# A change to a kernel

A Trainium2 kernel in raw Bass. Each change is traced through the code before it is run; then its result is given, and at the end why.

## The inputs

The reference program's inputs, by name, type and shape:

~~~text
x: float32 [2, 2048, 512]
cond_1024: float32 [2, 512]
L0_cond_W1: float32 [512, 512]
L0_cond_b1: float32 [512]
L0_cond_W2: float32 [512, 512]
L0_cond_b2: float32 [512]
L1_cond_W_z: float32 [512, 512]
L1_cond_U_z: float32 [512, 512]
L1_cond_C_z: float32 [512, 512]
L1_cond_b_z: float32 [512]
L1_cond_W_r: float32 [512, 512]
L1_cond_U_r: float32 [512, 512]
L1_cond_C_r: float32 [512, 512]
L1_cond_b_r: float32 [512]
L1_cond_W: float32 [512, 512]
L1_cond_U: float32 [512, 512]
L1_cond_C: float32 [512, 512]
L1_cond_b: float32 [512]
~~~

## The kernel

This version passes the check below.

~~~python
from contextlib import ExitStack
import concourse.bass as bass
from concourse import mybir
ALU = mybir.AluOpType
ACT = mybir.ActivationFunctionType
F32 = mybir.dt.float32
F16 = mybir.dt.float16
I32 = mybir.dt.int32
AX_X = mybir.AxisListType.X
RMAX = bass.bass_isa.ReduceOp.max
P = 128
R, Z, H = 0, 1, 2
H_SCALE = 2.0 ** 13
EXP_MASK = 0x7F800000
def gru_kernel(nc, x, cond, W1, b1, W2, b2, W_z, U_z, C_z, b_z, W_r, U_r, C_r, b_r, W, U, C, b, out):
    B, T, D = x.shape
    K = D // P
    S = K * B
    HC = K // 2
    HS = S // 2
    TB = P // B
    NB = T // TB
    G = 3
    GM = G * K
    UN = K
    PARTS, ADDENDS = 2, 3
    PLAIN = TB // UN - 1 - GM
    assert UN == K and PLAIN > 0
    with ExitStack() as ctx:
        def sb(name, shape, dt=F32):
            return ctx.enter_context(nc.sbuf_tensor(name, shape, dt))
        def psum(name):
            return ctx.enter_context(nc.psum_tensor(name, [P, 512], F32))
        ident = sb("ident", [P, P])
        w_in = sb("w_in", [P, GM, K, P])
        w_stage = sb("w_stage", [P, K, P])
        u_raw = sb("u_raw", [P, G, K, D])
        u_part = sb("u_part", [P, G, PARTS, K, D], F16)
        c_in = sb("c_in", [P, G, K, D])
        mlp_w = sb("mlp_w", [P, 2, K, D])
        mlp_wT = sb("mlp_wT", [P, 2, K, D])
        condT = sb("condT", [P, K, B])
        bias_in = sb("bias_in", [P, 5, K])
        mlp_pre = sb("mlp_pre", [P, 2, S])
        mlp_tanh = sb("mlp_tanh", [P, 2, S])
        mlp_sig = sb("mlp_sig", [P, 2, S])
        hidden = sb("hidden", [P, S])
        gate2 = sb("gate2", [P, S])
        v_raw = sb("v_raw", [P, G, S])
        v_bias = sb("v_bias", [P, GM, B])
        u_max = sb("u_max", [P, G])
        u_all = sb("u_all", [P, G])
        u_lim = sb("u_lim", [P, G])
        u_pow = sb("u_pow", [P, G])
        u_inv = sb("u_inv", [P, G])
        u_scale = sb("u_scale", [P, G])
        pre_scale = sb("pre_scale", [P, G])
        tanh_scale = sb("tanh_scale", [P, G])
        x_tok = sb("x_tok", [P, D])
        y_next = sb("y_next", [P, S, TB])
        y_cur = sb("y_cur", [P, S, TB])
        xp = sb("xp", [P, GM, 2 * TB, B])
        hist = sb("hist", [P, 2 * TB, S])
        oT = sb("oT", [P, S, TB])
        o_tok = sb("o_tok", [P, D])
        h_cur = sb("h_cur", [P, S])
        h_part = sb("h_part", [P, K, PARTS, B], F16)
        rh = sb("rh", [P, S])
        rh_part = sb("rh_part", [P, K, PARTS, B], F16)
        h_neg = sb("h_neg", [P, S])
        th_z = sb("th_z", [P, S])
        keep = sb("keep", [P, S])
        zn = sb("zn", [P, S])
        ps_z, ps_x, ps_o, ps_p = (psum(f"ps_{n}") for n in ("z", "x", "o", "p"))
        pair_r, pair_h = (ctx.enter_context(nc.psum_tensor(f"pair_{n}", [P, 2, 512], F32)) for n in "rh")
        ps_r, ps_h = ([pair[:, hf, :] for hf in range(2)] for pair in (pair_r, pair_h))
        SUM, TANH = 64, 96
        def cols(bank, m0, m1):
            return bank[:, ADDENDS * B * m0:ADDENDS * B * m1].rearrange("p (m a b) -> p m a b", a=ADDENDS, b=B)
        names = ("ld_misc ld_mlp ld_u ld_c ld_w ident_zero ident_ok "
                 "mlp_tr mlp_ev mlp1_mm mlp1_pre mlp1_th mlp1_sig mlp1_h mlp2_mm mlp2_pre mlp2_th mlp2_sig gate_ok "
                 "v_mm v_raw_ok v_ok umax_ok uall_ok upow scale_ok uhi u_ok w_ok "
                 "x_in x_tr y_ok y_copied proj0_mm proj0_ok wst_in proj_mm proj_ok o_sum o_tr o_ev out_st "
                 "seed0 h0_ready r0_mm r1_mm z_mm h0_mm h1_mm r0_sum r1_sum z_sum h0_sum h1_sum r0_th r1_th z_th h0_th h1_th "
                 "rh32_0 rh32_1 rh0 rh1 zn0 zn1 hn0 hn1 hs0 hs1 copied")
        s = {n: ctx.enter_context(nc.semaphore("s_" + n)) for n in names.split()}
        block = ctx.enter_context(nc.Block())
        chunked = lambda w: w.rearrange("(c p) n -> p c n", p=P)
        kb = lambda a: a.rearrange("p (k b) -> p k b", b=B)
        UG, WG, CG = (U_r, U_z, U), (W_r, W_z, W), (C_r, C_z, C)
        half = (slice(0, HS), slice(HS, S))
        BYTES = 16 * B
        @block.sync
        def _(sp):
            for k in range(K):
                sp.dma_start(condT[:, k, :], cond[:, k * P:(k + 1) * P].rearrange("b p -> p b"),
                             allow_slow_non_contiguous=True).then_inc(s["ld_misc"], 16)
            for n, v in enumerate((b1, b2, b_r, b_z, b)):
                sp.dma_start(bias_in[:, n, :], v.rearrange("(c p) -> p c", p=P),
                             allow_slow_non_contiguous=True).then_inc(s["ld_misc"], 16)
            for n, w in enumerate(UG):
                sp.dma_start(u_raw[:, n], chunked(w)).then_inc(s["ld_u"], 16)
            for n, w in enumerate((W1, W2)):
                sp.dma_start(mlp_w[:, n], chunked(w)).then_inc(s["ld_mlp"], 16)
            for n, w in enumerate(WG):
                for m in range(K):
                    sp.dma_start(w_in[:, n * K + m], chunked(w)[:, :, m * P:(m + 1) * P]).then_inc(s["ld_w"], 16)
            for n, w in enumerate(CG):
                sp.dma_start(c_in[:, n], chunked(w)).then_inc(s["ld_c"], 16)
            xb = [x[bb].rearrange("(n t) d -> n t d", t=TB) for bb in range(B)]
            ob = [out[bb].rearrange("(n t) d -> n t d", t=TB) for bb in range(B)]
            def load_x(n):
                for bb in range(B):
                    sp.dma_start(x_tok[bb * TB:(bb + 1) * TB, :], xb[bb][n]).then_inc(s["x_in"], 16)
            def store_out(n):
                for bb in range(B):
                    sp.dma_start(ob[bb][n], o_tok[bb * TB:(bb + 1) * TB, :]).then_inc(s["out_st"], 16)
            load_x(0)
            sp.wait_ge(s["x_tr"], 1)
            load_x(1)
            sp.wait_ge(s["w_ok"], G)
            with sp.Fori(0, NB) as n:
                sp.wait_ge(s["x_tr"], sp.snap(n + 2))
                load_x(sp.snap((n + 2) % NB))
                sp.wait_ge(s["o_ev"], sp.snap(n + 1))
                store_out(sp.snap((n + (NB - 1)) % NB))
                with sp.Fori(0, GM) as i:
                    sp.wait_ge(s["proj_mm"], sp.snap(n * GM + i + 1))
                    sp.dma_start(w_stage[:, :, :], w_in[:, i]).then_inc(s["wst_in"], 16)
            sp.wait_ge(s["o_ev"], NB + 1)
            store_out(NB - 1)
            sp.wait_ge(s["x_in"], BYTES * (NB + 2))
            sp.wait_ge(s["out_st"], BYTES * (NB + 2))
        @block.gpsimd
        def _(pool):
            nc.gpsimd.memset(ident[:, :], 0.0).then_inc(s["ident_zero"], 1)
            pool.wait_ge(s["ident_zero"], 1)
            nc.gpsimd.affine_select(out=ident[:, :], in_=ident[:, :], compare_op=ALU.not_equal, fill=1.0,
                                    base=0, pattern=[[-1, P]], channel_multiplier=1).then_inc(s["ident_ok"], 1)
            pool.wait_ge(s["umax_ok"], G)
            nc.gpsimd.partition_all_reduce(u_all[:, :], u_max[:, :], P, RMAX).then_inc(s["uall_ok"], 1)
        @block.tensor
        def _(pe):
            pe.wait_ge(s["ident_ok"], 1)
            def transpose_block(bank, src):
                for c in range(K):
                    last = nc.tensor.transpose(bank[:, c * P:(c + 1) * P], src(c), ident[:, :])
                return last
            pe.wait_ge(s["ld_mlp"], 32)
            for n in range(2):
                for ki in range(K):
                    i = n * K + ki
                    if i >= 2:
                        pe.wait_ge(s["mlp_ev"], i - 1)
                    transpose_block((ps_x, ps_p)[i % 2],
                                    lambda c: mlp_w[:, n, c, ki * P:(ki + 1) * P]).then_inc(s["mlp_tr"], 1)
            pe.wait_ge(s["ld_misc"], 16 * (5 + K))
            pe.wait_ge(s["mlp_ev"], 2 * K)
            def small_product(bank, col, weight, rhs):
                for m in range(K):
                    for k in range(K):
                        last = nc.tensor.matmul(bank[:, col + m * B:col + (m + 1) * B], weight[:, k, m * P:(m + 1) * P],
                                                rhs[:, k, :], start=(k == 0), stop=(k == K - 1))
                return last
            small_product(ps_o, 0, mlp_wT[:, 0], condT).then_inc(s["mlp1_mm"], 1)
            pe.wait_ge(s["mlp1_h"], 1)
            small_product(ps_o, 0, mlp_wT[:, 1], kb(hidden[:, :])).then_inc(s["mlp2_mm"], 1)
            pe.wait_ge(s["x_in"], BYTES)
            transpose_block(ps_x, lambda c: x_tok[:, c * P:(c + 1) * P]).then_inc(s["x_tr"], 1)
            pe.wait_ge(s["ld_c"], 16 * G)
            for g in range(G):
                last = small_product(ps_p, g * S, c_in[:, g], condT)
            last.then_inc(s["v_mm"], 1)
            def projection(bank, col, weight, k):
                return nc.tensor.matmul(bank[:, col:col + P], weight[:, k, :],
                                        y_next[:, k * B:(k + 1) * B, :].rearrange("p b t -> p (b t)"),
                                        start=(k == 0), stop=(k == K - 1))
            pe.wait_ge(s["w_ok"], G)
            pe.wait_ge(s["y_ok"], 1)
            pe.wait_ge(s["v_raw_ok"], 1)
            pe.wait_ge(s["gate_ok"], 1)
            for g, bank in enumerate((ps_x, ps_o, ps_p)):
                for m in range(K):
                    for k in range(K):
                        last = projection(bank, m * P, w_in[:, g * K + m], k)
                last.then_inc(s["proj0_mm"], 1)
            pe.wait_ge(s["u_ok"], G)
            pe.wait_ge(s["seed0"], G)
            pe.wait_ge(s["h0_ready"], 1)
            def tile_product(bank, m, g, gm, k, parts, first):
                for part in range(PARTS):
                    last = nc.tensor.matmul(cols(bank, m, m + 1)[:, 0, 0:PARTS, :].rearrange("p a b -> p (a b)"),
                                            u_part[:, g, part, k, gm * P:(gm + 1) * P],
                                            parts[:, k, :, :].rearrange("p a b -> p (a b)"),
                                            start=first and part == 0, stop=False, skip_group_check=True)
                return last
            def steps(t0, proj=None, turn=None):
                for u in range(UN):
                    t1 = pe.snap(t0 + (u + 1))
                    for kh in range(2):
                        pe.wait_ge(s[f"hs{kh}"], t1)
                        for mh in range(2):
                            for m in range(HC):
                                for k in range(kh * HC, (kh + 1) * HC):
                                    last = tile_product(ps_r[mh], m, R, mh * HC + m, k, h_part, k == 0 and m == 0)
                            if kh == 1:
                                last.then_inc(s[f"r{mh}_mm"], 1)
                    for m in range(K):
                        for k in range(K):
                            last = tile_product(ps_z, m, Z, m, k, h_part, k == 0 and m == 0)
                    last.then_inc(s["z_mm"], 1)
                    for mh in range(2):
                        for kh in range(2):
                            if mh == 0:
                                pe.wait_ge(s[f"rh{kh}"], t1)
                            for m in range(HC):
                                for k in range(kh * HC, (kh + 1) * HC):
                                    last = tile_product(ps_h[mh], m, H, mh * HC + m, k, rh_part, k == 0 and m == 0)
                        last.then_inc(s[f"h{mh}_mm"], 1)
                    for k in ((0,), (1,), (2, 3), ())[u] if proj is not None else ():
                        if k == 0:
                            pe.wait_ge(s["wst_in"], proj[0])
                            pe.wait_ge(s["y_ok"], proj[1])
                        last = projection(ps_p, 0, w_stage, k)
                        if k == K - 1:
                            last.then_inc(s["proj_mm"], 1)
                    if turn is not None and u == 0:
                        pe.wait_ge(s["x_in"], turn[0])
                        transpose_block(ps_x, lambda c: x_tok[:, c * P:(c + 1) * P]).then_inc(s["x_tr"], 1)
                    if turn is not None and u == 1:
                        put_out(turn[1])
            def put_out(nb):
                pe.wait_ge(s["o_sum"], nb)
                transpose_block(ps_o, lambda c: oT[:, c * B:(c + 1) * B, :].rearrange("p b t -> p (b t)"))\
                    .then_inc(s["o_tr"], 1)
            with pe.Fori(0, NB) as n:
                nb = pe.snap(n + 1)
                steps(pe.snap(n * TB), turn=(pe.snap(n * BYTES + 2 * BYTES), nb))
                y_count = pe.snap(n + 2)
                with pe.Fori(0, GM) as i:
                    steps(pe.snap(n * TB + i * UN + UN), proj=(pe.snap((n * GM + i + 1) * 16), y_count))
                with pe.Fori(0, PLAIN) as i:
                    steps(pe.snap(n * TB + i * UN + (1 + GM) * UN))
            put_out(NB + 1)
        @block.scalar
        def _(act):
            A = nc.scalar.activation
            act.sem_inc(s["out_st"], BYTES)
            for n, nm in enumerate(("mlp1", "mlp2")):
                act.wait_ge(s[nm + "_pre"], 1)
                A(mlp_tanh[:, n, :], mlp_pre[:, n, :], ACT.Tanh, scale=0.5).then_inc(s[nm + "_th"], 1)
            act.wait_ge(s["scale_ok"], 1)
            for g in range(G):
                A(u_part[:, g, 0], u_raw[:, g], ACT.Copy, scale=u_scale[:, g:g + 1]).then_inc(s["uhi"], 1)
            def seed(banks, g, at):
                src = xp[:, g * K:(g + 1) * K, at, :]
                if g == Z:
                    return A(cols(banks, 0, K)[:, :, ADDENDS - 1, :], src, ACT.Copy)
                to = banks[:, :, 0:ADDENDS * HS].rearrange("p h (m a b) -> p h m a b", a=ADDENDS, b=B)
                return A(to[:, :, :, ADDENDS - 1, :], src.rearrange("p (h m) b -> p h m b", h=2), ACT.Copy)
            act.wait_ge(s["proj0_ok"], 2 * G)
            for g, banks in ((R, pair_r), (Z, ps_z), (H, pair_h)):
                seed(banks, g, 0).then_inc(s["seed0"], 1)
            scale_reg = [act.alloc_register(f"tanh_scale_{g}") for g in range(G)]
            for g in range(G):
                act.reg_load(scale_reg[g], tanh_scale[0:1, g:g + 1].bitcast(I32))
            def tanh(to, bank, g, n, wait, t1, done):
                act.wait_ge(s[wait], t1)
                A(to, bank[:, SUM:SUM + n], ACT.Tanh, scale=scale_reg[g]).then_inc(s[done], 1)
            def steps(t0, ring, turn=None):
                for u in range(UN):
                    t1 = act.snap(t0 + (u + 1))
                    nxt = act.snap(ring + (u + 1) if u < UN - 1 else (ring + UN) % (2 * TB))
                    for hf in range(2):
                        tanh(ps_r[hf][:, TANH:TANH + HS], ps_r[hf], R, HS, f"r{hf}_sum", t1, f"r{hf}_th")
                    tanh(th_z[:, :], ps_z, Z, S, "z_sum", t1, "z_th")
                    seed(pair_r, R, nxt)
                    seed(ps_z, Z, nxt)
                    for hf in range(2):
                        tanh(ps_h[hf][:, TANH:TANH + HS], ps_h[hf], H, HS, f"h{hf}_sum", t1, f"h{hf}_th")
                    act.wait_ge(s["hn1"], t1)
                    seed(pair_h, H, nxt)
                    A(h_neg[:, :], h_cur[:, :], ACT.Copy, scale=-0.5)
                    A(hist[:, ring + u, :], h_cur[:, :], ACT.Copy).then_inc(s["copied"], 1)
                    if turn is not None and u == 1:
                        act.wait_ge(s["o_sum"], turn)
                        A(y_cur[:, :, :], y_next[:, :, :], ACT.Copy).then_inc(s["y_copied"], 1)
                    if turn is not None and u == 2:
                        put_out(turn)
            def put_out(nb):
                act.wait_ge(s["o_tr"], nb)
                act.wait_ge(s["out_st"], nb * BYTES if isinstance(nb, int) else act.snap(nb * BYTES))
                A(o_tok[:, :], ps_o[:, :], ACT.Copy).then_inc(s["o_ev"], 1)
            with act.Fori(0, NB) as n:
                steps(act.snap(n * TB), act.snap((n % 2) * TB), act.snap(n + 1))
                with act.Fori(0, TB // UN - 1) as i:
                    steps(act.snap(n * TB + i * UN + UN), act.snap((n % 2) * TB + i * UN + UN))
            put_out(NB + 1)
        @block.vector
        def _(dve):
            V = nc.vector
            dve.wait_ge(s["ld_u"], 16 * G)
            for g in range(G):
                V.tensor_reduce(u_max[:, g:g + 1], u_raw[:, g].rearrange("p k n -> p (k n)"), AX_X, ALU.max,
                                apply_absolute_value=True).then_inc(s["umax_ok"], 1)
            dve.wait_ge(s["uall_ok"], 1)
            V.tensor_scalar(u_lim[:, :], u_all[:, :], 1e-20, 1e20, ALU.max, ALU.min).then_inc(s["upow"], 1)
            dve.wait_ge(s["upow"], 1)
            V.tensor_scalar(u_pow[:, :].bitcast(I32), u_lim[:, :].bitcast(I32), EXP_MASK, None,
                            ALU.bitwise_and).then_inc(s["upow"], 1)
            dve.wait_ge(s["upow"], 2)
            V.tensor_scalar(u_inv[:, :].bitcast(I32), u_pow[:, :].bitcast(I32), EXP_MASK, None,
                            ALU.bitwise_xor).then_inc(s["upow"], 1)
            for g in range(G):
                V.tensor_scalar(tanh_scale[:, g:g + 1], u_pow[:, g:g + 1], 2.0 ** -28, None, ALU.mult)
            dve.wait_ge(s["upow"], 3)
            for g in range(G):
                V.tensor_scalar(pre_scale[:, g:g + 1], u_inv[:, g:g + 1], 2.0 ** (27 if g == H else 26), None, ALU.mult)
            V.tensor_scalar(u_scale[:, :], u_inv[:, :], 2.0 ** 13, None, ALU.mult).then_inc(s["scale_ok"], 1)
            dve.wait_ge(s["ld_w"], 16 * GM)
            dve.wait_ge(s["scale_ok"], 1)
            for g in range(G):
                wg = w_in[:, g * K:(g + 1) * K].rearrange("p m k n -> p (m k n)")
                V.tensor_scalar(wg, wg, pre_scale[:, g:g + 1], None, ALU.mult).then_inc(s["w_ok"], 1)
            for i in range(2 * K):
                dve.wait_ge(s["mlp_tr"], i + 1)
                V.tensor_copy(mlp_wT[:, i // K, i % K, :], (ps_x, ps_p)[i % 2][:, :]).then_inc(s["mlp_ev"], 1)
            dve.wait_ge(s["ld_misc"], 16 * (5 + K))
            def bcast(v):
                return v.unsqueeze(2).broadcast_to([P, K, B])
            for n, nm in enumerate(("mlp1", "mlp2")):
                dve.wait_ge(s[nm + "_mm"], 1)
                V.tensor_tensor(kb(mlp_pre[:, n, :]), kb(ps_o[:, 0:S]), bcast(bias_in[:, n, :]),
                                ALU.add).then_inc(s[nm + "_pre"], 1)
                dve.wait_ge(s[nm + "_th"], 1)
                V.tensor_scalar(mlp_sig[:, n, :], mlp_tanh[:, n, :], 0.5, 0.5, ALU.mult, ALU.add).then_inc(s[nm + "_sig"], 1)
                dve.wait_ge(s[nm + "_sig"], 1)
                if n == 0:
                    dve.wait_ge(s["mlp1_pre"], 1)
                    V.tensor_tensor(hidden[:, :], mlp_pre[:, 0, :], mlp_sig[:, 0, :], ALU.mult).then_inc(s["mlp1_h"], 1)
                else:
                    V.tensor_scalar(gate2[:, :], mlp_sig[:, 1, :], 2.0, None, ALU.add).then_inc(s["gate_ok"], 1)
            dve.wait_ge(s["gate_ok"], 1)
            def make_y(nb):
                dve.wait_ge(s["x_tr"], nb)
                V.tensor_tensor(y_next[:, :, :], ps_x[:, :].rearrange("p (c t) -> p c t", t=TB),
                                gate2[:, :].unsqueeze(2).broadcast_to([P, S, TB]), ALU.mult).then_inc(s["y_ok"], 1)
            make_y(1)
            dve.wait_ge(s["v_mm"], 1)
            for g in range(G):
                last = V.tensor_tensor(kb(v_raw[:, g, :]), kb(ps_p[:, g * S:(g + 1) * S]), bcast(bias_in[:, 2 + g, :]), ALU.add)
            last.then_inc(s["v_raw_ok"], 1)
            dve.wait_ge(s["v_raw_ok"], 1)
            for g in range(G):
                last = V.tensor_scalar(v_bias[:, g * K:(g + 1) * K, :], kb(v_raw[:, g, :]), pre_scale[:, g:g + 1], None, ALU.mult)
            last.then_inc(s["v_ok"], 1)
            for g in range(G):
                dve.wait_ge(s["uhi"], g + 1)
                flat = lambda a: a.rearrange("p k n -> p (k n)")
                V.scalar_tensor_tensor(flat(u_part[:, g, 1]), flat(u_raw[:, g]), u_scale[:, g:g + 1],
                                       flat(u_part[:, g, 0]), ALU.mult, ALU.subtract).then_inc(s["u_ok"], 1)
            dve.wait_ge(s["v_ok"], 1)
            for g, bank in enumerate((ps_x, ps_o, ps_p)):
                dve.wait_ge(s["proj0_mm"], g + 1)
                src = bank[:, :].rearrange("p (m b t) -> p m t b", b=B, t=TB)
                for bb in range(B):
                    V.tensor_tensor(xp[:, g * K:(g + 1) * K, 0:TB, bb], src[:, :, :, bb],
                                    v_bias[:, g * K:(g + 1) * K, bb:bb + 1].broadcast_to([P, K, TB]),
                                    ALU.add).then_inc(s["proj0_ok"], 1)
            V.memset(h_cur[:, :], 0.0)
            V.memset(h_neg[:, :], 0.0)
            V.memset(hist[:, TB:2 * TB, :], 0.0)
            V.memset(y_cur[:, :, :], 0.0)
            V.memset(h_part[:, 0:HC], 0.0).then_inc(s["hs0"], 1)
            V.memset(h_part[:, HC:K], 0.0).then_inc(s["hs1"], 1)
            V.memset(xp[:, :, TB:2 * TB, :], 0.0).then_inc(s["h0_ready"], 1)
            dve.wait_ge(s["h0_ready"], 1)
            dve.sem_inc(s["proj_mm"], 1)
            def total(bank, m, done):
                return V.tensor_reduce(bank[:, SUM:SUM + m * B].rearrange("p (m b) -> p m b", b=B),
                                       cols(bank, 0, m).rearrange("p m a b -> p m b a"), AX_X, ALU.add).then_inc(s[done], 1)
            def step(t1):
                kc = (slice(0, HC), slice(HC, K))
                def gated_high(hf):
                    dve.wait_ge(s[f"r{hf}_th"], t1)
                    V.scalar_tensor_tensor(rh_part[:, kc[hf], 0, :], kb(ps_r[hf][:, TANH:TANH + HS]), 1.0,
                                           kb(h_cur[:, half[hf]]), ALU.add, ALU.mult)
                def gated_full(hf):
                    V.scalar_tensor_tensor(rh[:, half[hf]], ps_r[hf][:, TANH:TANH + HS], 1.0, h_cur[:, half[hf]],
                                           ALU.add, ALU.mult).then_inc(s[f"rh32_{hf}"], 1)
                def gated_low(hf):
                    dve.wait_ge(s[f"rh32_{hf}"], t1)
                    V.tensor_tensor(rh_part[:, kc[hf], 1, :], kb(rh[:, half[hf]]), rh_part[:, kc[hf], 0, :],
                                    ALU.subtract).then_inc(s[f"rh{hf}"], 1)
                for hf in range(2):
                    dve.wait_ge(s[f"r{hf}_mm"], t1)
                    total(ps_r[hf], HC, f"r{hf}_sum")
                gated_high(0)
                gated_full(0)
                gated_high(1)
                gated_low(0)
                gated_full(1)
                gated_low(1)
                dve.wait_ge(s["z_mm"], t1)
                total(ps_z, K, "z_sum")
                dve.wait_ge(s["z_th"], t1)
                V.scalar_tensor_tensor(keep[:, :], th_z[:, :], 1.0, h_neg[:, :], ALU.subtract, ALU.mult)
                def take_new(hf):
                    dve.wait_ge(s[f"h{hf}_th"], t1)
                    V.scalar_tensor_tensor(zn[:, half[hf]], th_z[:, half[hf]], 1.0, ps_h[hf][:, TANH:TANH + HS],
                                           ALU.add, ALU.mult).then_inc(s[f"zn{hf}"], 1)
                def new_state(hf):
                    dve.wait_ge(s[f"zn{hf}"], t1)
                    c = half[hf]
                    V.scalar_tensor_tensor(h_part[:, kc[hf], 0, :], kb(zn[:, c]), H_SCALE / 2, kb(keep[:, c]), ALU.mult, ALU.add)
                    V.scalar_tensor_tensor(h_cur[:, c], zn[:, c], H_SCALE / 2, keep[:, c],
                                           ALU.mult, ALU.add).then_inc(s[f"hn{hf}"], 1)
                def low_part(hf):
                    dve.wait_ge(s[f"hn{hf}"], t1)
                    V.tensor_tensor(h_part[:, kc[hf], 1, :], kb(h_cur[:, half[hf]]), h_part[:, kc[hf], 0, :],
                                    ALU.subtract).then_inc(s[f"hs{hf}"], 1)
                dve.wait_ge(s["h0_mm"], t1)
                total(ps_h[0], HC, "h0_sum")
                take_new(0)
                dve.wait_ge(s["h1_mm"], t1)
                total(ps_h[1], HC, "h1_sum")
                new_state(0)
                take_new(1)
                low_part(0)
                new_state(1)
                low_part(1)
            def store_projection(count, i, ring):
                dve.wait_ge(s["proj_mm"], count)
                V.tensor_tensor(xp[:, i, bass.ds(ring, TB), :].rearrange("p t b -> p b t"),
                                ps_p[:, 0:P].rearrange("p (b t) -> p b t", t=TB),
                                v_bias[:, i, :].unsqueeze(2).broadcast_to([P, B, TB]), ALU.add).then_inc(s["proj_ok"], 1)
            def make_out(ring):
                V.scalar_tensor_tensor(oT[:, :, :], hist[:, bass.ds(ring, TB), :].rearrange("p t c -> p c t"), 1.0 / H_SCALE,
                                       y_cur[:, :, :], ALU.mult, ALU.add).then_inc(s["o_sum"], 1)
            def steps(t0, proj=None, turn=None):
                for u in range(UN):
                    step(dve.snap(t0 + (u + 1)))
                    if proj is not None and u == 2:
                        store_projection(*proj)
                    if turn is not None and u == 0:
                        make_out(turn[0])
                    if turn is not None and u == 2:
                        dve.wait_ge(s["y_copied"], turn[1])
                        make_y(turn[2])
            with dve.Fori(0, NB) as n:
                other = dve.snap(((n + 1) % 2) * TB)
                steps(dve.snap(n * TB), turn=(other, dve.snap(n + 1), dve.snap(n + 2)))
                with dve.Fori(0, GM) as i:
                    steps(dve.snap(n * TB + i * UN + UN), proj=(dve.snap(n * GM + i + 2), i, other))
                with dve.Fori(0, PLAIN) as i:
                    steps(dve.snap(n * TB + i * UN + (1 + GM) * UN))
            dve.wait_ge(s["copied"], T)
            make_out((NB - 1) % 2 * TB)
_INS = ["x", "cond_1024", "L0_cond_W1", "L0_cond_b1", "L0_cond_W2", "L0_cond_b2",
        "L1_cond_W_z", "L1_cond_U_z", "L1_cond_C_z", "L1_cond_b_z",
        "L1_cond_W_r", "L1_cond_U_r", "L1_cond_C_r", "L1_cond_b_r",
        "L1_cond_W", "L1_cond_U", "L1_cond_C", "L1_cond_b"]
def kernel(**inputs):
    import numpy as _np
    import concourse.bacc as _bacc
    from concourse import mybir as _mybir
    from concourse.bass_utils import run_bass_kernel_spmd as _run
    nc = _bacc.Bacc("TRN2", target_bir_lowering=False, num_devices=1)
    arrays, args = {}, []
    for name in _INS:
        a = _np.ascontiguousarray(inputs[name])
        arrays[f"in_{name}"] = a
        args.append(nc.dram_tensor(f"in_{name}", a.shape, _mybir.dt.from_np(a.dtype), kind="ExternalInput").ap())
    shape = inputs["x"].shape
    args.append(nc.dram_tensor("out_dram", shape, _mybir.dt.float32, kind="ExternalOutput").ap())
    gru_kernel(nc, *args)
    r = _run(nc, [arrays], core_ids=[0])
    return r.results[0]["out_dram"]
~~~

## The check

Each version is built for the chip and then run in the instruction-level simulator with its race detector on. The run must end, and the outputs must be finite and agree with the reference within bounds. A version can fail by a data race, a semaphore race, a deadlock, NaN or inf, wrong values, a read of memory that it has not written, or a refusal by the build. The simulator fills memory that was never written with NaN and refuses most reads of bytes that still belong to an earlier tile.

## Change 1, to the kernel above

~~~diff
--- before.py
+++ after.py
@@ -23,7 +23,9 @@
     G = 3
     GM = G * K
     UN = K
-    PARTS, ADDENDS = 2, 3
+    PARTS = 2
+    ADDENDS = (2 * PARTS + 1, 2 * PARTS + 1, PARTS + 1)
+    KEEP, NEW = 0, PARTS
     PLAIN = TB // UN - 1 - GM
     assert UN == K and PLAIN > 0
     with ExitStack() as ctx:
@@ -64,25 +66,27 @@
         oT = sb("oT", [P, S, TB])
         o_tok = sb("o_tok", [P, D])
         h_cur = sb("h_cur", [P, S])
-        h_part = sb("h_part", [P, K, PARTS, B], F16)
+        h_part = sb("h_part", [P, K, 2 * PARTS, B], F16)
         rh = sb("rh", [P, S])
         rh_part = sb("rh_part", [P, K, PARTS, B], F16)
         h_neg = sb("h_neg", [P, S])
         th_z = sb("th_z", [P, S])
         keep = sb("keep", [P, S])
+        z_mul = sb("z_mul", [P, S])
         zn = sb("zn", [P, S])
         ps_z, ps_x, ps_o, ps_p = (psum(f"ps_{n}") for n in ("z", "x", "o", "p"))
         pair_r, pair_h = (ctx.enter_context(nc.psum_tensor(f"pair_{n}", [P, 2, 512], F32)) for n in "rh")
         ps_r, ps_h = ([pair[:, hf, :] for hf in range(2)] for pair in (pair_r, pair_h))
         SUM, TANH = 64, 96
-        def cols(bank, m0, m1):
-            return bank[:, ADDENDS * B * m0:ADDENDS * B * m1].rearrange("p (m a b) -> p m a b", a=ADDENDS, b=B)
+        def cols(bank, g, m0, m1):
+            a = ADDENDS[g]
+            return bank[:, a * B * m0:a * B * m1].rearrange("p (m a b) -> p m a b", a=a, b=B)
         names = ("ld_misc ld_mlp ld_u ld_c ld_w ident_zero ident_ok "
                  "mlp_tr mlp_ev mlp1_mm mlp1_pre mlp1_th mlp1_sig mlp1_h mlp2_mm mlp2_pre mlp2_th mlp2_sig gate_ok "
                  "v_mm v_raw_ok v_ok umax_ok uall_ok upow scale_ok uhi u_ok w_ok "
                  "x_in x_tr y_ok y_copied proj0_mm proj0_ok wst_in proj_mm proj_ok o_sum o_tr o_ev out_st "
                  "seed0 h0_ready r0_mm r1_mm z_mm h0_mm h1_mm r0_sum r1_sum z_sum h0_sum h1_sum r0_th r1_th z_th h0_th h1_th "
-                 "rh32_0 rh32_1 rh0 rh1 zn0 zn1 hn0 hn1 hs0 hs1 copied")
+                 "rh32_0 rh32_1 rh0 rh1 keep_ok zn0 zn1 h_ok hs0 hs1 copied")
         s = {n: ctx.enter_context(nc.semaphore("s_" + n)) for n in names.split()}
         block = ctx.enter_context(nc.Block())
         chunked = lambda w: w.rearrange("(c p) n -> p c n", p=P)
@@ -189,7 +193,7 @@
             pe.wait_ge(s["h0_ready"], 1)
             def tile_product(bank, m, g, gm, k, parts, first):
                 for part in range(PARTS):
-                    last = nc.tensor.matmul(cols(bank, m, m + 1)[:, 0, 0:PARTS, :].rearrange("p a b -> p (a b)"),
+                    last = nc.tensor.matmul(cols(bank, g, m, m + 1)[:, 0, 0:ADDENDS[g] - 1, :].rearrange("p a b -> p (a b)"),
                                             u_part[:, g, part, k, gm * P:(gm + 1) * P],
                                             parts[:, k, :, :].rearrange("p a b -> p (a b)"),
                                             start=first and part == 0, stop=False, skip_group_check=True)
@@ -255,9 +259,10 @@
             def seed(banks, g, at):
                 src = xp[:, g * K:(g + 1) * K, at, :]
                 if g == Z:
-                    return A(cols(banks, 0, K)[:, :, ADDENDS - 1, :], src, ACT.Copy)
-                to = banks[:, :, 0:ADDENDS * HS].rearrange("p h (m a b) -> p h m a b", a=ADDENDS, b=B)
-                return A(to[:, :, :, ADDENDS - 1, :], src.rearrange("p (h m) b -> p h m b", h=2), ACT.Copy)
+                    return A(cols(banks, Z, 0, K)[:, :, ADDENDS[Z] - 1, :], src, ACT.Copy)
+                a = ADDENDS[g]
+                to = banks[:, :, 0:a * HS].rearrange("p h (m a b) -> p h m a b", a=a, b=B)
+                return A(to[:, :, :, a - 1, :], src.rearrange("p (h m) b -> p h m b", h=2), ACT.Copy)
             act.wait_ge(s["proj0_ok"], 2 * G)
             for g, banks in ((R, pair_r), (Z, ps_z), (H, pair_h)):
                 seed(banks, g, 0).then_inc(s["seed0"], 1)
@@ -276,9 +281,11 @@
                     tanh(th_z[:, :], ps_z, Z, S, "z_sum", t1, "z_th")
                     seed(pair_r, R, nxt)
                     seed(ps_z, Z, nxt)
+                    act.wait_ge(s["z_th"], t1)
+                    A(z_mul[:, :], th_z[:, :], ACT.Copy, scale=H_SCALE / 2, bias=H_SCALE / 2)
                     for hf in range(2):
                         tanh(ps_h[hf][:, TANH:TANH + HS], ps_h[hf], H, HS, f"h{hf}_sum", t1, f"h{hf}_th")
-                    act.wait_ge(s["hn1"], t1)
+                    act.wait_ge(s["h_ok"], t1)
                     seed(pair_h, H, nxt)
                     A(h_neg[:, :], h_cur[:, :], ACT.Copy, scale=-0.5)
                     A(hist[:, ring + u, :], h_cur[:, :], ACT.Copy).then_inc(s["copied"], 1)
@@ -376,9 +383,9 @@
             V.memset(xp[:, :, TB:2 * TB, :], 0.0).then_inc(s["h0_ready"], 1)
             dve.wait_ge(s["h0_ready"], 1)
             dve.sem_inc(s["proj_mm"], 1)
-            def total(bank, m, done):
+            def total(bank, g, m, done):
                 return V.tensor_reduce(bank[:, SUM:SUM + m * B].rearrange("p (m b) -> p m b", b=B),
-                                       cols(bank, 0, m).rearrange("p m a b -> p m b a"), AX_X, ALU.add).then_inc(s[done], 1)
+                                       cols(bank, g, 0, m).rearrange("p m a b -> p m b a"), AX_X, ALU.add).then_inc(s[done], 1)
             def step(t1):
                 kc = (slice(0, HC), slice(HC, K))
                 def gated_high(hf):
@@ -394,7 +401,7 @@
                                     ALU.subtract).then_inc(s[f"rh{hf}"], 1)
                 for hf in range(2):
                     dve.wait_ge(s[f"r{hf}_mm"], t1)
-                    total(ps_r[hf], HC, f"r{hf}_sum")
+                    total(ps_r[hf], R, HC, f"r{hf}_sum")
                 gated_high(0)
                 gated_full(0)
                 gated_high(1)
@@ -402,33 +409,32 @@
                 gated_full(1)
                 gated_low(1)
                 dve.wait_ge(s["z_mm"], t1)
-                total(ps_z, K, "z_sum")
+                total(ps_z, Z, K, "z_sum")
                 dve.wait_ge(s["z_th"], t1)
-                V.scalar_tensor_tensor(keep[:, :], th_z[:, :], 1.0, h_neg[:, :], ALU.subtract, ALU.mult)
-                def take_new(hf):
+                V.scalar_tensor_tensor(h_part[:, :, KEEP, :], kb(th_z[:, :]), 1.0, kb(h_neg[:, :]), ALU.subtract, ALU.mult)
+                V.scalar_tensor_tensor(keep[:, :], th_z[:, :], 1.0, h_neg[:, :], ALU.subtract, ALU.mult).then_inc(s["keep_ok"], 1)
+                def keep_low():
+                    dve.wait_ge(s["keep_ok"], t1)
+                    V.tensor_tensor(h_part[:, :, KEEP + 1, :], kb(keep[:, :]), h_part[:, :, KEEP, :], ALU.subtract)
+                def new_high_full(hf):
                     dve.wait_ge(s[f"h{hf}_th"], t1)
-                    V.scalar_tensor_tensor(zn[:, half[hf]], th_z[:, half[hf]], 1.0, ps_h[hf][:, TANH:TANH + HS],
-                                           ALU.add, ALU.mult).then_inc(s[f"zn{hf}"], 1)
-                def new_state(hf):
+                    n = ps_h[hf][:, TANH:TANH + HS]
+                    V.tensor_tensor(h_part[:, kc[hf], NEW, :], kb(z_mul[:, half[hf]]), kb(n), ALU.mult)
+                    V.tensor_tensor(zn[:, half[hf]], z_mul[:, half[hf]], n, ALU.mult).then_inc(s[f"zn{hf}"], 1)
+                def new_low(hf):
                     dve.wait_ge(s[f"zn{hf}"], t1)
-                    c = half[hf]
-                    V.scalar_tensor_tensor(h_part[:, kc[hf], 0, :], kb(zn[:, c]), H_SCALE / 2, kb(keep[:, c]), ALU.mult, ALU.add)
-                    V.scalar_tensor_tensor(h_cur[:, c], zn[:, c], H_SCALE / 2, keep[:, c],
-                                           ALU.mult, ALU.add).then_inc(s[f"hn{hf}"], 1)
-                def low_part(hf):
-                    dve.wait_ge(s[f"hn{hf}"], t1)
-                    V.tensor_tensor(h_part[:, kc[hf], 1, :], kb(h_cur[:, half[hf]]), h_part[:, kc[hf], 0, :],
+                    V.tensor_tensor(h_part[:, kc[hf], NEW + 1, :], kb(zn[:, half[hf]]), h_part[:, kc[hf], NEW, :],
                                     ALU.subtract).then_inc(s[f"hs{hf}"], 1)
                 dve.wait_ge(s["h0_mm"], t1)
-                total(ps_h[0], HC, "h0_sum")
-                take_new(0)
+                total(ps_h[0], H, HC, "h0_sum")
+                keep_low()
+                new_high_full(0)
                 dve.wait_ge(s["h1_mm"], t1)
-                total(ps_h[1], HC, "h1_sum")
-                new_state(0)
-                take_new(1)
-                low_part(0)
-                new_state(1)
-                low_part(1)
+                total(ps_h[1], H, HC, "h1_sum")
+                new_low(0)
+                new_high_full(1)
+                new_low(1)
+                V.tensor_tensor(h_cur[:, :], keep[:, :], zn[:, :], ALU.add).then_inc(s["h_ok"], 1)
             def store_projection(count, i, ring):
                 dve.wait_ge(s["proj_mm"], count)
                 V.tensor_tensor(xp[:, i, bass.ds(ring, TB), :].rearrange("p t b -> p b t"),
~~~

### Trace

1. The diff, hunk by hunk.
- Constants: `PARTS = 2`, `ADDENDS` becomes the tuple (5, 5, 3), indexed by R, Z, H = 0, 1, 2; `KEEP, NEW = 0, 2`.
- Buffers: `h_part` becomes [P, K, 4, B] fp16; `z_mul` [P, S] fp32 is new; `cols` takes `g`; semaphores `hn0 hn1` go, `keep_ok h_ok` come.
- PE: `tile_product` writes `ADDENDS[g] - 1` column groups of ps_r, ps_z, ps_h.
- ACT: `seed` uses per-gate strides; a new Copy writes `z_mul` after a `z_th` wait; `hn1` becomes `h_ok`.
- DVE: `total` takes `g`; the state update splits into keep and new parts, and `h_cur` is written last.

2. Sizes. `transpose_block` puts K blocks of 128 columns in a 512-column bank, and the four-entry projection schedule is indexed by `u`, so K = 4. `PLAIN > 0` needs TB/4 > 13, so TB of at least 56, and B is at most 2. With B = 2: TB = 64, S = 8, HC = 2, HS = 4, PLAIN = 3.

3. Do the wider column groups run into SUM at 64? For ps_z, 5·2·4 = 40 columns, 0 to 39. For each ps_r half, 5·2·2 = 20. For each ps_h half, 3·2·2 = 12. Sums are at 64..71 at most and tanh results at 96..99. Nothing overlaps. SBUF grows by 32 bytes for `h_part` and 32 for `z_mul` per partition, which needs no total.

4. Matmul shapes. For R and Z the output slice is `[:, 0, 0:4, :]`, 8 columns, and `parts[:, k, :, :]` from `h_part` is 4·2 = 8. For H the output is 0:2, 4 columns, and `rh_part` gives 4. The seed sits in group 4, 4 and 2 respectively: `to[:, :, :, a - 1, :]` with `a * HS` = 20 or 12 columns per half, divided as (m=2, a, b=2). The strides in `seed`, `cols` and `total` agree.

5. Accumulation flags. In ps_z the start matmul is m = 0, k = 0, part 0. The Trainium skill's PSUM page says that the first flagged matmul clears bits for the bank's written quadrants and leaves data alone. Columns 10..17 for m = 1 then find clear bits, overwrite at k = 0 part 0, and add afterwards. Seed columns 8..9, 18..19 and so on are never a matmul target, so the ACT data survives the clear. In ps_r the start comes at kh = 0, and kh = 1 only adds. The new widths leave that pattern sound.

6. First values of `h_part`. `V.memset(h_part[:, 0:HC], 0.0)` and its partner cover all four part slots, so PE at t1 = 1 reads zeros with hs0 = hs1 = 1. No NaN enters. `keep`, `z_mul` and `zn` are each written inside the step before being read.

7. May DVE overwrite `h_part` KEEP while PE still reads the old state? The write follows `dve.wait_ge(s["z_mm"], t1)` and `z_th`. In PE's order all r and z matmuls, the only readers of `h_part`, are at or before the one that increments `z_mm`. The skill's tensor page says matmuls complete in program order. The earlier write point, after z and before the candidate product, is safe.

8. Is the keep part complete when PE starts the next step? `keep_low` carries no increment of its own. It precedes `new_low(0)`, which increments `hs0`, on the same DVE queue, described by the skill as strict FIFO with a pipe flush between ops. Thus hs0 reaching t+1 covers KEEP and KEEP+1 for all four chunks, and NEW and NEW+1 for chunks 0 and 1. hs1 covers the rest.

9. DVE reads after its own writes. `keep_low` reads `keep` and KEEP after `keep_ok` ≥ t1, incremented by the second of the two writers. `new_low(hf)` waits on `zn{hf}`, incremented after the NEW write. The last addition reads `keep` and both halves of `zn`, with `keep_ok`, `zn0` and `zn1` all waited for already in this step. Each has one increment per step, values 1, 2, ..., T.

10. `h_cur` is the suspicious one: DVE waited on `hn0` and `hn1` before, but waits nowhere on `h_ok`. Does `gated_high(0)` of the next step read it stale? At t = 2 it first passes `r0_th` ≥ 2. On ACT that tanh comes after `act.wait_ge(s["h_ok"], 1)` of step 1. The chain h_cur write, h_ok, ACT, r0_th, DVE is complete, for every trip, including the edges between Fori bodies since t0 runs on by UN. `r0_mm` alone would not have covered it, because hs1 is incremented before the sum.

11. ACT's use of `h_cur`: `h_neg` and `hist` copies follow `h_ok`. The next DVE write of `h_cur` comes after `z_th` and `h1_th` of the following step, which ACT issues after those copies. `h_neg` is overwritten after `h_ok`, hence after both DVE keep instructions read it. Its next read follows the next `z_th`. Ordered both ways.

12. `z_mul`. ACT reads `th_z` after waiting for its own `z_th` ≥ t1, incremented by an instruction ahead in its queue, so it cannot block. DVE reads `z_mul` after `h0_th`, whose tanh follows the Copy on ACT's strict FIFO. The overwrite in the next step comes after `h_ok`, behind both reads. Is the operand legal? The skill's ScalarE page gives scale and bias as immediates, computing `scale * in + bias`; the Copy takes 4096 for both. SBUF to SBUF, fp32.

13. PSUM banks. `new_high_full(0)` reads ps_h[0] twice after `h0_th`; meanwhile PE or ACT may be on ps_h[1], another bank. `seed(pair_h)` touches both banks only after `h_ok`, behind every DVE read of them. PE reaches ps_h again only after rh0 of the next step, which needs r0_th issued after that seed. Seeds for pair_r and ps_z precede h0_th on ACT, and PE's next r matmuls need hs0, which needs h0_th. No bank is shared unordered.

14. Operands on DVE. `tensor_tensor` of `z_mul` and `n` has one PSUM input. All start at partition 0, so no quadrant mismatch. fp16 outputs go to SBUF only.

15. Values. `keep` = (tanh − 1)(−h/2) = (1 − z)h; `z_mul` = 4096·tanh + 4096 = 8192·z; `zn` = 8192·z·n. The sum is the old `h_cur`. The four fp16 parts sum to the same state, bounded near 8192, below fp16's limit, with a residual for each term. R and Z totals over five addends give U·h plus the seed, at the unchanged scale.

16. Names: no `hn` user remains, every `cols` and `total` call carries a gate, and `ADDENDS` is indexed everywhere. Waits on `h_ok` and `keep_ok` have matching increments.

17. Weighing: no fault met. The riskiest new access is the next step's read of `h_cur` in `gated_high`, closed by `act.wait_ge(s["h_ok"], t1)` ahead of the next `r0_th`. The remaining doubt is the builder's treatment of the Copy's constant bias. The forecast is a pass.

Verdict before the run: it passes the check (chance of passing: 90 in 100).

### Result

The version passed the check.

## Why change 1 passed

A near version failed with a data race:

~~~text
RaceCondition: Single-core race (core 0)
READ(h_part) without proper synchronization with prior op WRITE(h_part) which is DVE instruction #65, but this READ is only synchronized with DVE instructions through #63.
Prior Instruction I-2187 : DVE TensorScalarPtr out=[dt.float16@h_part_set:[[32, 128], [8, 4], [1, 2]]] in=[dt.float32@th_z_set:[[8, 128], [1, 8]], 1, dt.float32@h_neg_set:[[8, 128], [1, 8]]] op0=AluOpType.subtract reverse0=False op1=AluOpType.mult reverse1=False apply_transpose=False is_tensor_scalar_addr=False is_scalar_tensor_tensor=True is_tensor_tensor_scan=False negate_second_output=False 
[cut]
~~~

From that version to this one:

~~~diff
--- before.py
+++ after.py
@@ -412,15 +412,14 @@
                 total(ps_z, Z, K, "z_sum")
                 dve.wait_ge(s["z_th"], t1)
+                V.scalar_tensor_tensor(h_part[:, :, KEEP, :], kb(th_z[:, :]), 1.0, kb(h_neg[:, :]), ALU.subtract, ALU.mult)
                 V.scalar_tensor_tensor(keep[:, :], th_z[:, :], 1.0, h_neg[:, :], ALU.subtract, ALU.mult).then_inc(s["keep_ok"], 1)
-                def keep_parts():
-                    V.scalar_tensor_tensor(h_part[:, :, KEEP, :], kb(th_z[:, :]), 1.0, kb(h_neg[:, :]), ALU.subtract, ALU.mult)
+                def keep_low():
                     dve.wait_ge(s["keep_ok"], t1)
                     V.tensor_tensor(h_part[:, :, KEEP + 1, :], kb(keep[:, :]), h_part[:, :, KEEP, :], ALU.subtract)
-                def new_full(hf):
+                def new_high_full(hf):
                     dve.wait_ge(s[f"h{hf}_th"], t1)
-                    V.tensor_tensor(zn[:, half[hf]], z_mul[:, half[hf]], ps_h[hf][:, TANH:TANH + HS],
-                                    ALU.mult).then_inc(s[f"zn{hf}"], 1)
-                def new_high(hf):
-                    V.tensor_tensor(h_part[:, kc[hf], NEW, :], kb(z_mul[:, half[hf]]), kb(ps_h[hf][:, TANH:TANH + HS]), ALU.mult)
+                    n = ps_h[hf][:, TANH:TANH + HS]
+                    V.tensor_tensor(h_part[:, kc[hf], NEW, :], kb(z_mul[:, half[hf]]), kb(n), ALU.mult)
+                    V.tensor_tensor(zn[:, half[hf]], z_mul[:, half[hf]], n, ALU.mult).then_inc(s[f"zn{hf}"], 1)
                 def new_low(hf):
                     dve.wait_ge(s[f"zn{hf}"], t1)
@@ -429,12 +428,10 @@
                 dve.wait_ge(s["h0_mm"], t1)
                 total(ps_h[0], H, HC, "h0_sum")
-                keep_parts()
-                new_full(0)
-                new_high(0)
+                keep_low()
+                new_high_full(0)
                 dve.wait_ge(s["h1_mm"], t1)
                 total(ps_h[1], H, HC, "h1_sum")
                 new_low(0)
-                new_full(1)
-                new_high(1)
+                new_high_full(1)
                 new_low(1)
                 V.tensor_tensor(h_cur[:, :], keep[:, :], zn[:, :], ALU.add).then_inc(s["h_ok"], 1)
~~~

The tightest place is DVE reading back its own fp16 write in `h_part`. The Trainium skill's VectorE page says the pipe flush does not make a same-engine read-after-write safe, so the semaphore must cover the write. Here the KEEP write stands before the `keep` write that carries `.then_inc(s["keep_ok"], 1)`, and `keep_low` waits for that count before reading both. In `new_high_full` the NEW write likewise precedes the `zn` write that increments `zn{hf}`, on which `new_low` waits.

The near version put the KEEP write inside `keep_parts`, after the instruction that increments `keep_ok`, and before `dve.wait_ge(s["keep_ok"], t1)`. That wait could be met without it. The message fits: the write of `h_part` from `th_z` and `h_neg` is DVE #65, while the read is ordered only through #63, likely the `keep` write, with `total(ps_h[0], H, HC, "h0_sum")` likely between. The cut message does not name the reader; it is likely the `KEEP + 1` subtraction.

By the same rule `new_full` incremented `zn{hf}` before `new_high` wrote NEW, so `new_low` looks exposed too; no run shows that (not run).

On a chip. No chip run of this version is shown, and a pass in the simulator leaves that open.

The trace in hindsight. The forecast was right. Step 9 decided it: `keep_ok` is incremented "by the second of the two writers", and `zn{hf}` after the NEW write, which is what the near version reversed.

Step 7 is false in "the only readers of `h_part`": DVE also reads it, KEEP in `keep_low` and NEW in `new_low`. Its ordering against PE still holds.

Step 13 is false in "PE or ACT may be on ps_h[1]" during `new_high_full(0)`: only PE may. ACT's tanh there waits for `h1_sum`, which DVE increments later, and its seed waits for `h_ok`.

Step 12 miscounts in "behind both reads": DVE reads `z_mul` four times a step, twice in each `new_high_full` call. All four stand before the increment of `h_ok`, so its ordering holds.

The pass settles the builder doubt of step 17 over the Copy's constant bias.

To carry over. When a DVE write is moved or split from its neighbours, check that every DVE write a later DVE read depends on stands at or before a DVE compute instruction whose increment the read has waited on, directly or through another engine as with `h_cur` here, or that an explicit drain stands between.
